# A change to a kernel

A Trainium2 kernel in raw Bass. Each change is traced through the code before it is run; then its result is given, and at the end why.

## The inputs

The reference program's inputs, by name, type and shape:

~~~text
L0_attn_a_x: float32 [8, 256, 128]
L0_attn_a_Mq: float32 [128, 512]
L0_attn_a_Mk: float32 [128, 512]
L0_attn_a_Mv: float32 [128, 128]
L0_attn_b_wq: float32 [128, 128]
L0_attn_b_w_down: float32 [128, 64]
L0_attn_b_wk_up: float32 [64, 128]
L0_attn_b_wv_up: float32 [64, 128]
L0_attn_b_wo: float32 [128, 128]
L0_ffn_w_gate: float32 [128, 8]
L0_ffn_b_gate: float32 [8]
L0_ffn_W1: float32 [8, 128, 512]
L0_ffn_b1: float32 [8, 512]
L0_ffn_W2: float32 [8, 512, 128]
L0_ffn_b2: float32 [8, 128]
~~~

## The kernel

This version passes the check below. Parts that the changes do not touch are left out, as marked.

~~~python
from contextlib import ExitStack
import numpy as np
import concourse.bass as bass
from concourse import mybir
ALU = mybir.AluOpType
ACT = mybir.ActivationFunctionType
AX = mybir.AxisListType
F32 = mybir.dt.float32
BF16 = mybir.dt.bfloat16
I32 = mybir.dt.int32
U32 = mybir.dt.uint32
P = 128
D = 128
B = 8
T = 256
NT = B * T // P
EPS = 1e-5
HA = 8
KA = 64
VA = D // HA
RT = T // HA
SCALE_A = 1.0 / 8.0
NE = 8
MLP = 512
MC = MLP // P
SLOTS = NT + NE - 1
REGION = NT * P
ROWS = NE * REGION + (SLOTS - NT) * P
HB = 16
DB = D // HB
LAT = 64
PAGE = 32
NPG = T // PAGE
SCALE_B = float(1.0 / np.sqrt(np.float32(DB)))
MASKED = -1e30
class Chain:
    def __init__(self, eng, sem):
        self.eng, self.sem, self.base, self.k = eng, sem, 0, 0
    def inc(self, ins):
        ins.then_inc(self.sem, 1)
        self.k += 1
    def wait(self):
        self.eng.wait_ge(self.sem, self.base + self.k)
    def link(self, ins):
        self.inc(ins)
        self.wait()
    def restart(self, base):
        self.base, self.k = base, 0
def build(nc, x_in, Mq_in, Mk_in, Mv_in, wq_in, wdown_in, wkup_in, wvup_in, wo_in,
          wg_in, bg_in, W1_in, b1_in, W2_in, b2_in, cst_in, sel_in, out, xs_dram):
    with ExitStack() as ctx:
        def sb(name, shape, dt=F32):
            return ctx.enter_context(nc.sbuf_tensor(name, shape, dt))
        def sem(name):
            return ctx.enter_context(nc.semaphore(name))
# ... lines 56 to 60 left out
        def const(name):
            a, b = CST[name]
            return cst[:, a:b]
# ... lines 64 to 72 left out
        QT = sb("QT", [P, 2, HA, P])
        keys = sb("keys", [P, 2 * 2 * 4 * HA * RT])
        KH = keys[:, 0:2 * 4 * HA * RT].rearrange("p (a s j i) -> p a s j i", a=2, s=4, i=RT)
        Va = sb("Va", [P, 2, 2, HA * VA])
        E = sb("E", [P, 4, 2, 2, T])
# ... lines 78 to 81 left out
        OT = sb("OT", [P, 2, 2, 4, RT])
# ... lines 83 to 135 left out
        ms = sb("ms", [P, 2, 2, 24], BF16)
        mT = sb("mT", [24, 2, T], BF16)
        rsum = sb("rsum", [P, 2, HB])
        OTb = vs[:, :, :, :, :].rearrange("p s h c n -> p (s h c n)").rearrange(
# ... lines 140 to 147 left out
        pb = [ctx.enter_context(nc.psum_tensor(f"bank{i}", [P, 512], F32)) for i in range(4)]
        S4 = ctx.enter_context(nc.psum_tensor("S4", [P, 4, 512], F32))
        S = [S4[:, 0:2, :], S4[:, 2:4, :]]
# ... lines 151 to 178 left out
        bs = {k: sem(f"b_{k}") for k in
              ("const", "chain0", "zero", "xb", "p1", "latT", "turnq", "p2", "turnk", "v", "vb", "chain", "split", "rep", "tq", "qT", "tk",
               "kT", "kTa", "s", "max", "mchain", "ms", "mt", "mT", "mrow0", "mrow1", "st", "exp", "pv", "ot", "on", "rsum", "att",
               "at", "attT", "y", "x")}
        b_loaded = sem("b_loaded")
# ... lines 184 to 195 left out
        def own(n, c):
            return n == 3 or (n == 1 and isinstance(c, int) and c >= B - 2)
        def normed(n, c, p):
            if own(n, c):
                return yg[:, 2 * c:2 * c + 2, :]
            return xnb[:, p, :, :]
        def waits(eng, s, value):
            if not isinstance(value, int) or value > 0:
                eng.wait_ge(s, value)
        def live(tile):
            return not isinstance(tile, int) or 0 <= tile < SLOTS
        def there(b):
            return not isinstance(b, int) or 0 <= b < B
        def b_rounds(eng, round_):
            for b in (-1, 0):
                round_(b, b % 2)
            with eng.Fori(0, 2) as h:
                round_(h * 2 + 1, 1)
                round_(h * 2 + 2, 0)
            for b in range(5, B + 1):
                round_(b, b % 2)
        def router_at(b, point):
            return {(5, 0): 1, (6, 0): 2, (7, 0): 3, (7, 1): 4, (7, 2): 5, (7, 3): 6, (8, 0): 7}.get(
                (b, point) if isinstance(b, int) else None)
        def b_parts(eng, chain, p, k):
            def part(i, k):
                m = ((0, 2, 5), (0, 1, 4))[i][k]
                return (qs, ks)[i][:, p, :, :, 8 * m:8 * m + 8].rearrange("p u h d -> p (u h) d")
            def view(t, i):
                return t[:, i, :, :].rearrange("p u (h d) -> p (u h) d", d=DB)
# ... lines 226 to 238 left out
        def slot_steps(eng, step, last):
            held = None
            for s in range(-1, 3):
                held = step(s, s % 2, held)
            each = 6
            with eng.Fori(0, (SLOTS - 5) // each) as k:
                held = None
                for i in range(each):
                    held = step(k * each + (3 + i), (3 + i) % 2, held)
            held = None
            for s in range(SLOTS - 2, last + 1):
                held = step(s, s % 2, held)
# ... lines 251 to 253 left out
        def _(sp):
# ... lines 255 to 280 left out
                def load(s, par):
                    at = sp.value_load(row[0:1, bass.ds(s, 1)], min_val=0, max_val=ROWS - P)
                    waits(sp, f["xt"], s - 1)
                    sp.dma_start(xg[:, par, :], xs_dram[bass.ds(at, P), :]).then_inc(f[f"in{par}"], 16)
# ... lines 285 to 290 left out
            def b_maxima_rows():
                for b in range(B):
                    for i in range(2):
                        sp.wait_ge(bs["mT"], b * 2 + i + 1)
                        for h in range(2):
                            for k in range(3):
                                r = 64 * h + 56 + k
                                j = (h * 3 + k) * 4
                                sp.dma_start(qT[r:r + 1, b % 2, 4 * i:4 * i + 4, :], mT[j:j + 4, i, :]
                                             ).then_inc(bs[f"mrow{i}"], 16)
            ffn_loads(0)
# ... lines 302 to 322 left out
        def _(dve):
            def norm_stats(n, c, p):
                s = norm[n]
                for u in range(2):
                    dve.bn_stats(stat[:, p, u, :], x[:, bass.ds(c * 2 + u, 1), :].squeeze(1)).then_inc(s["stats"], 1)
                dve.wait_ge(s["stats"], c * 2 + 2)
                dve.sem_inc(s["go"], 1)
                for u in range(2):
                    last = dve.bn_aggr(mv[:, p, u, :], stat[:, p, u, :])
                last.then_inc(s["mv"], 1)
            def norm_apply(n, c, p):
                s = norm[n]
                dve.wait_ge(s["rstd"], c + 1)
                if own(n, c):
                    if n == 1:
                        dve.wait_ge(copied, len(copies))
                elif isinstance(c, int) and c < 2:
                    if n > 0:
                        dve.wait_ge(norm[n - 1]["xt"], B)
                        if n == 2:
                            dve.wait_ge(ffn[0][f"scat{p}"], 16 * (NT // 2 - 2))
                else:
                    dve.wait_ge(s["xt"], c - 1)
                    if n % 2:
                        dve.wait_ge(ffn[n // 2][f"scat{p}"], (c - p) * 16)
                for u in range(2):
                    last = dve.tensor_scalar(normed(n, c, p)[:, u, :], x[:, bass.ds(c * 2 + u, 1), :].squeeze(1),
                                             mv[:, p, u, 0:1], rstd[:, p, u:u + 1], ALU.subtract, ALU.mult)
                last.then_inc(s["xn"], 1)
            def route_logits(n, c, p, bank):
# ... lines 353 to 356 left out
                chain.link(dve.tensor_tensor(lg[:, :, :], bank[:, 0:2 * NE].rearrange("p (t e) -> p t e", e=NE),
                                             bg[:, :].unsqueeze(1).to_broadcast([P, 2, NE]), ALU.add))
                chain.link(dve.tensor_reduce(lmax[:, :], lg[:, :, :], AX.X, ALU.max))
                lmb = lmax[:, :].unsqueeze(2).to_broadcast([P, 2, NE])
                chain.inc(dve.tensor_tensor(lsub[:, bass.ds(c * 2, 2), :], lg[:, :, :], lmb, ALU.subtract))
                chain.link(dve.tensor_tensor(cand[:, :, :], lg[:, :, :], lmb, ALU.is_equal))
                chain.link(dve.tensor_tensor(cand[:, :, :], cand[:, :, :],
                                             const("order").unsqueeze(1).to_broadcast([P, 2, NE]), ALU.mult))
                chain.link(dve.tensor_reduce(cmax[:, :], cand[:, :, :], AX.X, ALU.max))
                chain.link(dve.tensor_tensor(onehot[:, :, :], cand[:, :, :],
                                             cmax[:, :].unsqueeze(2).to_broadcast([P, 2, NE]), ALU.is_equal))
# ... lines 368 to 384 left out
            def router_first(n, h):
                if there(h - 2): route_logits(n, h - 2, h % 2, pb[3])
            def router_second(n, h):
                if there(h - 2): route_places(n, h - 2, h % 2, pb[3])
            def a_norm(c):
                if there(c): norm_apply(0, c, c % 2)
                if there(c + 1):
                    dve.wait_ge(x_loaded[(c + 1) // 2], 16)
                    norm_stats(0, c + 1, (c + 1) % 2)
# ... lines 394 to 401 left out
            def a_evacuate(b, p, i):
                dve.wait_ge(a_proj, b * 5 + 2 * i + 1)
                evacuate_a(dve, p, i, 0).then_inc(a_evd, 1)
            def a_step(b, hp, p, lag, nxt):
                g = b * 4 + hp
                dve.wait_ge(a_scores, g + 1)
                dve.tensor_reduce(nmax[:, hp, :], S4[:, 2 * (hp % 2):2 * (hp % 2) + 2, :]
                                  .rearrange("p h (c q) -> p h c q", c=2), AX.X, ALU.max,
                                  negate=True).then_inc(a_max, 1)
                if nxt and hp < 3:
# ... lines 412 to 418 left out
                if isinstance(b, int) and 4 * b + hp + 2 < B:
# ... lines 420 to 422 left out
                    norm_apply(0, 4 * b + hp + 2, hp % 2)
                if hp == 0 and there(b - 3):
                    route_logits(0, b - 3, 1 - p, pb[3])
                if hp == 1:
                    if there(b - 3): route_places(0, b - 3, 1 - p, pb[3])
                if hp == 2:
                    if there(b - 1): dve.wait_ge(a_x, b)
                    if there(b - 2): norm_apply(1, b - 2, p)
                    if there(b - 1):
                        norm_stats(1, b - 1, 1 - p)
            def a_recip(g, q):
                dve.wait_ge(a_exp, g + 1)
                dve.reciprocal(rden[:, q, :], den[:, q, :]).then_inc(a_rden, 1)
            def a_outT(g, q):
                dve.wait_ge(a_av, g + 1)
                dve.tensor_copy(OT[:, :, :, q, :], pb[2][:, 0:128].rearrange("p (h j i) -> p h j i", h=2, j=2)
                                ).then_inc(a_ot, 1)
            def a_add(b, bank=pb[3]):
                dve.wait_ge(a_f, b + 1)
                xs = x[:, bass.ds(b * 2, 2), :]
                dve.tensor_tensor(xs, xs, bank[:, 0:256].rearrange("p (h c) -> p h c", h=2), ALU.add
                                  ).then_inc(a_x, 1)
# ... lines 445 to 492 left out
            def ffn_weights(n):
                f = ffn[n]
                chain = Chain(dve, f["chain"])
                chain.restart(9)
                dve.wait_ge(f["exp"], 2)
                chain.link(dve.tensor_reduce(route_p[:, 1, :], lexp[:, :, :], AX.X, ALU.add))
                chain.link(dve.reciprocal(route_p[:, 0, :], route_p[:, 1, :]))
# ... lines 500 to 524 left out
            def ffn_add(n, c):
                f = ffn[n]
                dve.wait_ge(gathered[c], 32 * n + 32)
                for t in (2 * c, 2 * c + 1):
                    dve.scalar_tensor_tensor(out=x[:, t, :], in0=yg[:, t, :], scalar=route_p[:, 0, t:t + 1],
                                             in1=x[:, t, :], op0=ALU.mult, op1=ALU.add).then_inc(f["x"], 1)
# ... lines 531 to 548 left out
            def b_kT(b, p, i):
                dve.wait_ge(bs["tk"], b * 2 + i + 1)
                src = pb[0][0:64, :].bitcast(BF16).rearrange("p (n t) -> p n t", n=4)
                dve.tensor_copy(kT[0:64, p, 4 * i:4 * i + 4, 0, :], src).then_inc(bs["kT"], 1)
            def b_repeat(b, p):
                dve.wait_ge(bs["split"], b + 1)
                waits(dve, bs["tk"], b * 2 - 2)
                for t, hi, mid in ((qs, (0, 1), (2, 3)), (ks, (0, 2), (1, 3))):
                    v = t[:, p, :, :, :].rearrange("p u h c -> p (u h) c")
                    dst = v[:, :, 8 * hi[1]:8 * hi[1] + 32].rearrange("p n (m d) -> p n m d", d=8)[:, :, 0:4:3, :]
                    dve.tensor_copy(dst, v[:, :, 0:8].unsqueeze(2).to_broadcast([P, 2 * HB, 2, 8]))
                    last = dve.tensor_copy(v[:, :, 8 * mid[1]:8 * mid[1] + 8], v[:, :, 8 * mid[0]:8 * mid[0] + 8])
                last.then_inc(bs["rep"], 1)
            def b_max(b, q):
                if q % 2 == 0:
                    waits(dve, bs["ms"], 2 * b - 1 + q // 2)
                for d in range(2):
                    h0 = 4 * q + 2 * d
                    dve.wait_ge(bs["s"], (b * 4 + q) * 3 + d + 1)
                    dve.tensor_reduce(nm[:, 1, h0:h0 + 2], pb[2 + d][:, :].rearrange("p (h k) -> p h k", h=2),
                                      AX.X, ALU.max, negate=True).then_inc(bs["max"], 1)
                dve.wait_ge(bs["s"], (b * 4 + q) * 3 + 3)
                dve.tensor_reduce(nm[:, 0, 4 * q:4 * q + 4], S4[:, 3, :].rearrange("p (h k) -> p h k", h=4),
                                  AX.X, ALU.max, negate=True).then_inc(bs["max"], 1)
            def b_normal(b, u):
                dve.wait_ge(bs["on"], b * 2 + u + 1)
                o = pb[1][:, :].rearrange("p (h r) -> p h r", r=32)
                dve.reciprocal(rsum[:, u, :], o[:, :, DB]).then_inc(bs["rsum"], 1)
                dve.wait_ge(bs["rsum"], b * 2 + u + 1)
                waits(dve, bs["at"], b)
                dve.tensor_tensor(att[:, u, :].rearrange("p (h d) -> p h d", d=DB), o[:, :, 0:DB],
                                  rsum[:, u, :].unsqueeze(2).to_broadcast([P, HB, DB]), ALU.mult
                                  ).then_inc(bs["att"], 1)
            def b_turn_q(b):
                dve.wait_ge(bs["p1"], b + 1)
                if not isinstance(b, int) or b > 1:
                    dve.wait_ge(bs["split"], b)
                b_turn(b, 0, lambda u: pb[0][:, u * D:(u + 1) * D], bs["turnq"])
            def b_turn_k(b):
                dve.wait_ge(bs["p2"], b + 1)
                b_turn(b, 1, lambda u: pb[0][:, 2 * u * D:(2 * u + 1) * D], bs["turnk"])
            def b_round(b, p):
                n, nn, nnn, l = there(b + 1), there(b + 2), there(b + 3), there(b - 1)
                if isinstance(b, int) and b == 5:
                    dve.wait_ge(bs["x"], 4)
                    for c in range(2):
                        norm_stats(3, c, c)
                b_router(b, 0, (6, 7), router_first)
                if isinstance(b, int) and b == 7:
                    dve.wait_ge(bs["x"], 6)
                    norm_stats(3, 4, 0)
                    b_router(b, 0, (7,), router_second)
                if n: b_kT(b + 1, 1 - p, 0)
                if isinstance(b, int) and b == 5:
                    norm_apply(3, 0, 0)
                if isinstance(b, int) and b in (5, 6):
                    norm_stats(3, b - 3, (b - 3) % 2)
                if l: b_normal(b - 1, 0)
                if isinstance(b, int) and b == 7:
                    norm_apply(3, 4, 0)
                b_router(b, 0, (5, 6), router_second)
                b_router(b, 1, (7,), router_first)
                if n: b_max(b + 1, 0)
                if n: b_max(b + 1, 1)
                if n: b_kT(b + 1, 1 - p, 1)
                if isinstance(b, int) and b == 7:
                    norm_stats(3, 5, 1)
                if l: b_normal(b - 1, 1)
                if isinstance(b, int) and b == 7:
                    norm_apply(3, 5, 1)
                b_router(b, 1, (7,), router_second)
                if isinstance(b, int) and b == 8:
                    norm_apply(3, 6, 0)
                b_router(b, 2, (7,), router_first)
                if n:
                    dve.wait_ge(bs["mt"], b * 2 + 3)
                    waits(dve, bs["mrow0"], (b + 1) * 96)
                    dve.tensor_copy(mT[:, 0, :], pb[2][0:24, 0:P].bitcast(BF16)).then_inc(bs["mT"], 1)
                    b_max(b + 1, 2)
                if nn: b_repeat(b + 2, p)
                if nnn: b_turn_q(b + 3)
                if l:
                    dve.wait_ge(bs["at"], b)
                    dve.tensor_copy(attT[:, :, :], pb[1][:, 0:T].rearrange("p (u t) -> p u t", u=2)
                                    ).then_inc(bs["attT"], 1)
                b_router(b, 0, (8,), router_first)
                b_router(b, 2, (7,), router_second)
                b_router(b, 3, (7,), router_first)
                if n: b_max(b + 1, 3)
                if nnn: b_turn_k(b + 3)
                if l:
                    dve.wait_ge(bs["y"], b)
                    xs = x[:, bass.ds((b - 1) * 2, 2), :]
                    dve.tensor_tensor(xs, xs, pb[1][:, 0:T].rearrange("p (u c) -> p u c", u=2), ALU.add
                                      ).then_inc(bs["x"], 1)
                if isinstance(b, int) and b >= 7:
                    dve.wait_ge(bs["x"], b)
                    norm_stats(3, b - 1, (b - 1) % 2)
                b_router(b, 3, (7,), router_second)
                b_router(b, 0, (8,), router_second)
                if isinstance(b, int) and b in (5, 6):
                    for c in ((1, 2) if b == 5 else (3,)):
                        norm_apply(3, c, c % 2)
            def b_router(b, point, rounds, what):
                if isinstance(b, int) and b in rounds:
                    what(1, router_at(b, point))
            chain0 = Chain(dve, bs["chain0"])
            for c in range(B + 1):
                if c < B:
                    ffn_add(0, c)
                    dve.wait_ge(ffn[0]["x"], 2 * c + 2)
                    norm_stats(2, c, c % 2)
                if c > 0:
                    norm_apply(2, c - 1, (c - 1) % 2)
                if c == 2: b_turn_q(0)
                if c == 3:
                    b_turn_k(0)
                    dve.wait_ge(bs["turnk"], 1)
                if c in (4, 5, 6): b_parts(dve, chain0, 0, c - 4)
                if c == 5: b_turn_q(1)
                if c == 6: b_turn_k(1)
            dve.sem_inc(bs["split"], 1)
            b_repeat(0, 0)
            b_rounds(dve, b_round)
            norm_apply(3, B - 1, 1)
            for h in range(B, B + 2):
                router_first(1, h)
                router_second(1, h)
            dve.wait_ge(ffn[1]["chain1"], 7 * B)
            dve.sem_inc(ffn[1]["exp"], 1)
            ffn_table(1)
            ffn_weights(1)
# ... lines 681 to 684 left out
        def _(act):
            def norm_out(n, c, p, bank):
                s = norm[n]
                act.wait_ge(s["xt"], c + 1)
                if n % 2:
                    dst = xnTb[:, p, :, :]
                elif c < 2:
                    dst = xb[:, c, :].rearrange("p (u t) -> p u t", u=2)
                else:
                    dst = xnT[:, 2 * c:2 * c + 2, :]
                act.copy(dst, bank[:, 0:T].rearrange("p (t c) -> p t c", t=2)).then_inc(s["xnT"], 1)
            norm_out(0, 0, 0, pb[2])
            norm_out(0, 1, 1, pb[3])
            def a_evacuate(b, p, i):
                act.wait_ge(a_proj, b * 5 + 2 * i + 2)
                evacuate_a(act, p, i, 1).then_inc(a_eva, 1)
            def a_step(b, hp, p, lag, nxt):
# ... lines 702 to 712 left out
                if nxt and hp < 2:
                    a_evacuate(b + 1, 1 - p, hp)
                if hp == 3 and there(b - 2):
                    norm_out(1, b - 2, p, pb[3])
                if isinstance(b, int) and 4 * b + hp + 2 < B:
# ... lines 718 to 735 left out
            def ffn_exp(n):
                f = ffn[n]
                act.wait_ge(f["exp"], 1)
                act.activation(lexp[:, :, :], lsub[:, :, :], ACT.Exp).then_inc(f["exp"], 1)
            def ffn_tiles(n):
                f = ffn[n]
                def step(s, par, held):
                    if live(s - 3):
                        at = act.value_load(row[0:1, bass.ds(s - 3, 1)], min_val=0, max_val=ROWS - P)
                    if live(s - 1):
                        act.wait_ge(f["ht"], s)
                        waits(act, f["y"], s - 2)
                        act.activation(hT[:, 1 - par, :, :], S4[:, 3 - par, :].rearrange("p (c t) -> p c t", c=MC),
                                       ACT.Relu).then_inc(f["hT"], 1)
                    if live(s - 3):
                        act.wait_ge(f["yo"], s - 2)
                        act.dma_start(xs_dram[bass.ds(at, P), :], yo[:, 1 - par, :]
                                      ).then_inc(f[f"out{1 - par}"], 16)
                slot_steps(act, step, SLOTS + 2)
            norm_out(1, 6, 0, pb[1])
            norm_out(1, 7, 1, pb[1])
            ffn_exp(0)
            ffn_tiles(0)
            def b_latent(b):
                act.wait_ge(bs["p1"], b + 1)
                waits(act, bs["p2"], b)
                act.copy(latT[:, :], pb[0][0:LAT, T:2 * T]).then_inc(bs["latT"], 1)
            def b_v(b, p):
                act.wait_ge(bs["p2"], b + 1)
                src = pb[0][:, :].rearrange("p (u i h d) -> p u i h d", u=2, i=2, d=DB)
                waits(act, bs["vb"], b - 1)
                act.copy(vst[:, p, :, :].rearrange("p u (h d) -> p u h d", d=DB), src[:, :, 1, :, :]).then_inc(bs["v"], 1)
            def b_qT(b, p, i):
                act.wait_ge(bs["tq"], b * 2 + i + 1)
                src = pb[0][:, :].bitcast(BF16).rearrange("p (n t) -> p n t", n=4)
                act.copy(qT[:, p, 4 * i:4 * i + 4, :], src).then_inc(bs["qT"], 1)
            def b_kT(b, p, i):
                act.wait_ge(bs["tk"], b * 2 + i + 1)
                src = pb[0][64:128, :].bitcast(BF16).rearrange("p (n t) -> p n t", n=4)
                act.copy(kT[64:128, p, 4 * i:4 * i + 4, 1, :], src).then_inc(bs["kTa"], 1)
            def b_exp(b, q):
                act.wait_ge(bs["st"], b * 4 + q + 1)
                waits(act, bs["pv"], b * 4 + q - 1)
                act.activation(Eb[:, q % 2, :, :], S4[:, 0:3, :], ACT.Exp, scale=SCALE_B).then_inc(bs["exp"], 1)
            def b_outT(b, p, q):
                act.wait_ge(bs["pv"], b * 4 + q + 1)
                act.copy(OTb[:, p, q, :], pb[1][:, 0:T]).then_inc(bs["ot"], 1)
            def b_round(b, p):
                n, nnn, c, l = there(b + 1), there(b + 3), there(b), there(b - 1)
                if n: b_qT(b + 1, 1 - p, 0)
                if router_at(b, 0) == 3: b_router(b, 0)
                if l: b_outT(b - 1, 1 - p, 3)
                if router_at(b, 0) in (2, 7): b_router(b, 0)
                if n: b_kT(b + 1, 1 - p, 0)
                if c: b_exp(b, 0)
                if router_at(b, 0) == 1: b_router(b, 0)
                b_router(b, 1)
                if n: b_qT(b + 1, 1 - p, 1)
                if c: b_exp(b, 1)
                if c: b_outT(b, p, 0)
                if n: b_kT(b + 1, 1 - p, 1)
                if c: b_exp(b, 2)
                b_router(b, 2)
                if nnn: b_latent(b + 3)
                if c: b_outT(b, p, 1)
                if nnn: b_v(b + 3, 1 - p)
                if c: b_outT(b, p, 2)
                if c: b_exp(b, 3)
                b_router(b, 3)
                if n:
                    act.wait_ge(bs["mt"], b * 2 + 4)
                    waits(act, bs["mrow1"], (b + 1) * 96)
                    act.copy(mT[:, 1, :], pb[2][0:24, 0:P].bitcast(BF16)).then_inc(bs["mT"], 1)
            def b_router(b, point):
                h = router_at(b, point)
                if h is not None:
                    norm_out(3, h - 1, (h - 1) % 2, pb[2])
            for c in range(B):
                norm_out(2, c, c % 2, pb[2 + c % 2])
                if c in (0, 2): b_latent(c // 2)
                if c in (1, 4): b_v(c // 3, c // 3)
            b_rounds(act, b_round)
            norm_out(3, B - 1, 1, pb[2])
            ffn_exp(1)
            ffn_tiles(1)
        @block.gpsimd
        def _(pool):
            pool.memset(zeros[:, :], 0.0).then_inc(pool_const, 1)
            pool.memset(consts[:, 0, :], EPS).then_inc(pool_const, 1)
            pool.memset(consts[:, 1, :], -0.5).then_inc(pool_const, 1)
            pool.memset(sofar[:, :], 0.0).then_inc(pool_const, 1)
            pool.memset(xnT[:, NT:NT + 2, :], 0.0).then_inc(pool_const, 1)
            pool.wait_ge(pool_const, 5)
            def inverse_deviation(n, c, p):
                s = norm[n]
                pool.wait_ge(s["mv"], c + 1)
                pool.tensor_tensor(rstd[:, p, :], mv[:, p, :, 1], consts[:, 0, :], ALU.add).then_inc(s["vareps"], 1)
                pool.wait_ge(s["vareps"], c + 1)
                pool.tensor_tensor(rstd[:, p, :], rstd[:, p, :], consts[:, 1, :], ALU.pow).then_inc(s["rstd"], 1)
            def scatter(n, c, p):
                f = ffn[n]
                pool.wait_ge(f["pos"], c + 1)
                pool.sem_inc(f["go"], 1)
                for u in range(2):
                    place = pos[:, 2 * c + u:2 * c + u + 1] if own(2 * n + 1, c) else posb[:, p, u:u + 1]
                    pool.indirect_dma_start(out=xs_dram, out_offset=bass.IndirectOffsetOnAxis(place, 0),
                                            in_=normed(2 * n + 1, c, p)[:, u, :], in_offset=None).then_inc(f[f"scat{p}"], 16)
            for c in range(3):
                inverse_deviation(0, c, c % 2)
            pool.memset(Vb[:, :, :, :, :], 0.0).then_inc(bs["const"], 1)
            pool.wait_ge(bs["const"], 1)
            pool.memset(Vb[:, :, :, :, DB:DB + 1], 1.0).then_inc(bs["const"], 1)
            def a_stage(b, p):
                pool.tensor_tensor(xb[:, p, :].rearrange("p (u t) -> p u t", u=2), xnT[:, bass.ds(b * 2, 2), :],
                                   zeros[:, :].unsqueeze(1).to_broadcast([P, 2, P]), ALU.add).then_inc(a_xb, 1)
            def a_values(g, q, p, reuse):
                pool.wait_ge(a_rden, g + 1)
                if reuse:
                    pool.wait_ge(a_av, g - 3)
                v = Va[:, p, :, :].unsqueeze(1).to_broadcast([P, 2, 2, HA * VA])
                r = rden[:, q, :].rearrange("p (h c) -> p h c", h=2).unsqueeze(3).to_broadcast([P, 2, 2, HA * VA])
                pool.tensor_tensor(vs[:, q, :, :, :], v, r, ALU.mult).then_inc(a_vs, 1)
            def a_batch(b, p, lag, ahead):
                for hp in range(4):
# ... lines 860 to 868 left out
                    a_values(b * 4 + hp, hp, p, lag)
                    if hp == 1 and there(b - 3):
                        scatter(0, b - 3, 1 - p)
                    if hp == 2 and there(b - 1):
                        inverse_deviation(1, b - 1, 1 - p)
            for b in range(3):
# ... lines 875 to 888 left out
            def gather(n, c):
                f = ffn[n]
                for t in (2 * c, 2 * c + 1):
                    pool.indirect_dma_start(out=yg[:, t, :], out_offset=None, in_=xs_dram,
                                            in_offset=bass.IndirectOffsetOnAxis(pos[:, t:t + 1], 0)
                                            ).then_inc(gathered[c], 16)
            def all_out(n):
                f = ffn[n]
                pool.wait_ge(f["out0"], 16 * ((SLOTS + 1) // 2))
                pool.wait_ge(f["out1"], 16 * (SLOTS // 2))
            all_out(0)
            for c in range(B + 1):
                if c < B:
                    gather(0, c)
                if c > 0:
                    inverse_deviation(2, c - 1, (c - 1) % 2)
            def b_stage(b, p):
                pool.tensor_tensor(xb[:, p, :].rearrange("p (u t) -> p u t", u=2), xnT[:, bass.ds(b * 2, 2), :],
                                   zeros[:, :].unsqueeze(1).to_broadcast([P, 2, P]), ALU.add).then_inc(bs["xb"], 1)
            def b_split(b, p):
                chain = Chain(pool, bs["chain"])
                chain.restart((b - 1) * 9)
                pool.wait_ge(bs["turnq"], b + 1)
                pool.wait_ge(bs["turnk"], b + 1)
                if isinstance(b, int) and b == 1:
                    pool.wait_ge(bs["split"], 1)
                waits(pool, bs["tk"], b * 2 - 2)
                for k in range(3):
                    b_parts(pool, chain, p, k)
                assert chain.k == 9
                pool.sem_inc(bs["split"], 1)
            def b_maxima(b, i):
                chain = Chain(pool, bs["mchain"])
                chain.restart((b * 2 + i) * 4)
                pool.wait_ge(bs["max"], b * 12 + 6 * i + 6)
                waits(pool, bs["mt"], b * 2 + i - 1)
                def half(t):
                    return t[:, :, 8 * i:8 * i + 8].rearrange("p u (n h) -> p u n h", h=2)
                parts = ms[:, i, :, :].rearrange("p u (h k n) -> p u n h k", h=2, k=3)
                chain.link(pool.tensor_tensor(parts[:, :, :, :, 0], half(nm), zeros[:, 0:16].rearrange(
                    "p (u n h) -> p u n h", u=2, h=2), ALU.add))
                chain.inc(pool.tensor_tensor(half(nmr), half(nm), parts[:, :, :, :, 0], ALU.subtract))
                chain.link(pool.tensor_tensor(parts[:, :, :, :, 1], half(nm), parts[:, :, :, :, 0], ALU.subtract))
                chain.link(pool.tensor_tensor(parts[:, :, :, :, 2], half(nmr), parts[:, :, :, :, 1], ALU.subtract))
                pool.sem_inc(bs["ms"], 1)
            def b_place_v(b, p):
                pool.wait_ge(bs["v"], b + 1)
                waits(pool, bs["pv"], b * 4 - 4)
                z = zeros[:, :].rearrange("p (h d) -> p h d", d=DB)
                for u in range(2):
                    last = pool.tensor_tensor(Vb[:, p, u, :, 0:DB], vst[:, p, u, :].rearrange("p (h d) -> p h d", d=DB), z,
                                              ALU.add)
                last.then_inc(bs["vb"], 1)
            def b_round(b, p):
                if isinstance(b, int) and b == 5:
                    for c in range(2):
                        inverse_deviation(3, c, c)
                if there(b + 1):
                    b_place_v(b + 1, 1 - p)
                if there(b + 2):
                    b_split(b + 2, p)
                if isinstance(b, int) and b in (5, 6):
                    inverse_deviation(3, b - 3, (b - 3) % 2)
                if there(b + 1):
                    b_maxima(b + 1, 0)
                if there(b + 4):
                    pool.wait_ge(bs["latT"], b + 3)
                    b_stage(b + 4, p)
                if there(b + 1):
                    b_maxima(b + 1, 1)
                if isinstance(b, int) and b == 6:
                    scatter(1, 0, 0)
                if isinstance(b, int) and b == 7:
                    inverse_deviation(3, 4, 0)
                    scatter(1, 1, 1)
                    inverse_deviation(3, 5, 1)
                    for c in (2, 3):
                        scatter(1, c, c % 2)
                    inverse_deviation(3, 6, 0)
                    scatter(1, 4, 0)
                if isinstance(b, int) and b == 8:
                    inverse_deviation(3, 7, 1)
                    scatter(1, 5, 1)
            pool.wait_ge(norm[2]["xnT"], B)
            pool.wait_ge(bs["latT"], 1)
            b_stage(2, 0)
            b_rounds(pool, b_round)
            for c in (6, 7):
                scatter(1, c, c % 2)
            all_out(1)
            for c in range(B):
                gather(1, c)
        @block.tensor
        def _(pe):
            def norm_transpose(n, c, p, bank):
                s = norm[n]
                pe.wait_ge(s["xn"], c + 1)
                if n % 2 == 0 and not (n == 0 and c < 2):
                    waits(pe, s["xnT"], c - (0 if n == 0 else 1))
                for u in range(2):
                    last = pe.transpose(bank[:, u * P:(u + 1) * P], normed(n, c, p)[:, u, :], ident)
                last.then_inc(s["xt"], 1)
            def logits(n, c, p, bank):
                pe.wait_ge(norm[2 * n + 1]["xnT"], c + 1)
                for u in range(2):
                    last = pe.matmul(bank[:, u * NE:(u + 1) * NE], xnTb[:, p, u, :], wg[:, :], start=True, stop=True)
                last.then_inc(ffn[n]["logits"], 1)
            def ranks(n, c, bank):
                f = ffn[n]
                pe.wait_ge(f["counts"], c + 1)
                waits(pe, f["chain2"], c * 5)
                pe.matmul(bank[:, 2 * NE:3 * NE], const("ones"), sofar[:, :], start=True, stop=False)
                pe.matmul(bank[:, 2 * NE:3 * NE], const("before"), pair[:, :], start=False, stop=True
                          ).then_inc(f["rank"], 1)
            def totals(n):
                f = ffn[n]
                pe.wait_ge(f["chain2"], 5 * B)
                pe.matmul(pb[3][:, 3 * NE:4 * NE], const("ones"), sofar[:, :], start=True, stop=True
                          ).then_inc(f["totals"], 1)
# ... lines 1008 to 1010 left out
            def a_project(b, p, i, free):
# ... lines 1012 to 1016 left out
                for bank in range(2 if i < 2 else 1):
# ... lines 1018 to 1022 left out
                    if i < 2:
                        M = (Mq, Mk)[i]
# ... lines 1025 to 1038 left out
            def a_values_out(g, q):
                pe.wait_ge(a_vs, g + 1)
                for h in range(2):
                    for c in range(2):
                        for jp in range(4):
                            last = pe.matmul(pb[2][32 * jp:32 * jp + 32, 64 * h:64 * h + 64],
                                             vs[:, q, h, c, 32 * jp:32 * jp + 32],
                                             E[:, q, h, c, 64 * jp:64 * jp + 64], start=(c == 0), stop=(c == 1))
                last.then_inc(a_av, 1)
            def a_final(b, bank=pb[3]):
                pe.wait_ge(a_ot, b * 4 + 4)
                for h in range(2):
                    for jj in range(2):
                        last = pe.matmul(bank[:, h * P:(h + 1) * P], OT[:, h, jj, :, :],
                                         const("pick")[:, jj * P:(jj + 1) * P], start=(jj == 0), stop=(jj == 1))
                last.then_inc(a_f, 1)
            def a_step(b, hp, p, lag, nxt):
# ... lines 1056 to 1067 left out
                last.then_inc(a_scores, 1)
                if hp == 0 and there(b - 3): logits(0, b - 3, 1 - p, pb[3])
                if hp == 1 and there(b - 3): ranks(0, b - 3, pb[3])
                if hp == 3 and there(b - 2):
                    pe.wait_ge(a_x, b)
                    norm_transpose(1, b - 2, p, pb[3])
                if nxt and hp < 3:
                    a_project(b + 1, 1 - p, hp, True)
                if hp == 2 and lag:
                    if there(b - 3):
                        pe.wait_ge(ffn[0]["pos"], b - 2)
                    if isinstance(b, int) and b == 1:
# ... lines 1080 to 1138 left out
                                  ).then_inc(f["h"], 1)
                    if live(s - 1):
                        pe.wait_ge(f["hb"], s)
                        waits(pe, f["hT"], s - 2)
                        for c in range(MC):
                            last = pe.transpose(S4[:, 3 - par, c * P:(c + 1) * P],
                                                hb[:, 1 - par, c * P:(c + 1) * P], ident)
                        last.then_inc(f["ht"], 1)
                    if live(s - 2):
                        pe.wait_ge(f["hT"], s - 1)
                        waits(pe, f["yo"], s - 3)
                        for c in range(MC):
                            last = pe.matmul(pb[1 + par][:, 0:D], hT[:, par, c, :],
                                             W2[:, bass.ds(e2, 1), c, :].squeeze(1), start=(c == 0), stop=(c == MC - 1))
                        last.then_inc(f["y"], 1)
                    return e, before
                slot_steps(pe, step, SLOTS + 1)
            ffn_tiles(0)
            def b_q(b, p):
                if isinstance(b, int) and b < 2:
                    pe.wait_ge(norm[2]["xnT"], b + 1)
                else:
                    pe.wait_ge(bs["xb"], b - 1)
                for u in range(2):
                    pe.matmul(pb[0][:, u * D:(u + 1) * D], xb[:, p, u * P:(u + 1) * P], wq[:, :], start=True, stop=True)
                pe.matmul(pb[0][0:LAT, T:2 * T], wdown[:, :], xb[:, p, :], start=True, stop=True).then_inc(bs["p1"], 1)
            def b_kv(b):
                pe.wait_ge(bs["latT"], b + 1)
                pe.wait_ge(bs["turnq"], b + 1)
                for u in range(2):
                    last = pe.matmul(pb[0][:, 2 * u * D:2 * (u + 1) * D], latT[:, u * P:(u + 1) * P], wkv[:, :],
                                     start=True, stop=True)
                last.then_inc(bs["p2"], 1)
            def b_transpose(src, p, i, done):
                dst = pb[0][:, :].bitcast(BF16)
                for n in range(4):
                    for u in range(2):
                        last = pe.transpose(dst[:, n * T + u * P:n * T + (u + 1) * P],
                                            src[:, p, u, 2 * (4 * i + n):2 * (4 * i + n) + 2, :]
                                            .rearrange("p h c -> p (h c)"), identb[:, :])
                last.then_inc(done, 1)
            def b_tq(b, p, i):
                if i == 0:
                    pe.wait_ge(bs["rep"], b + 1)
                b_transpose(qs, p, i, bs["tq"])
            def b_tk(b, p, i):
                pe.wait_ge(bs["qT"], b * 2 + i + 1)
                b_transpose(ks, p, i, bs["tk"])
            def b_scores(b, p, q):
                if q % 2 == 0:
                    pe.wait_ge(bs["qT"], b * 2 + 1 + q // 2)
                    kT_there(b, q // 2)
                if q % 2 == 0:
                    waits(pe, bs["mT"], b * 2 + q // 2)
                before = (b * 4 + q) * 3 - 2
                for d in range(2):
                    n = 2 * q + d
                    waits(pe, bs["max"], before + d)
                    pe.matmul(pb[2 + d][:, :], qT[:, p, n, P:T], kT[:, p, n, :, :], start=True, stop=True
                              ).then_inc(bs["s"], 1)
                waits(pe, bs["max"], before + 2)
                for d in range(2):
                    n = 2 * q + d
                    last = pe.matmul(S4[:, 3, d * T:(d + 1) * T], qT[:, p, n, 0:P], kT[:, p, n, :, 0:P],
                                     start=True, stop=True)
                last.then_inc(bs["s"], 1)
            def kT_there(b, i):
                pe.wait_ge(bs["kT"], b * 2 + i + 1)
                pe.wait_ge(bs["kTa"], b * 2 + i + 1)
            def b_scoresT(b, p, q):
                if q % 2 == 0:
                    pe.wait_ge(bs[f"mrow{q // 2}"], (b + 1) * 96)
                waits(pe, bs["exp"], b * 4 + q)
                for d in range(2):
                    for h in range(2):
                        n = 2 * q + d
                        pe.matmul(S4[:, d, h * T:(h + 1) * T], kT[:, p, n, h, 0:P], qT[:, p, n, :], start=True, stop=True)
                        last = pe.matmul(S4[:, 2, (2 * d + h) * P:(2 * d + h + 1) * P], kT[:, p, n, h, P:T],
                                         qT[:, p, n, P:T], start=True, stop=True)
                last.then_inc(bs["st"], 1)
            def b_mt(b, i):
                pe.wait_ge(bs["ms"], b * 2 + i + 1)
                for u in range(2):
                    last = pe.transpose(pb[2][0:24, 0:P].bitcast(BF16)[:, u * P:(u + 1) * P], ms[:, i, u, :], identb[:, :])
                last.then_inc(bs["mt"], 1)
            def b_values(b, p, q):
                if q == 0:
                    pe.wait_ge(bs["vb"], b + 1)
                pe.wait_ge(bs["exp"], b * 4 + q + 1)
                for h in range(4):
                    pe.matmul(pb[1][32 * h:32 * h + 32, 0:T], Vb[:, p, 0, 4 * q + h, :],
                              Eb[:, q % 2, h // 2, (h % 2) * T:(h % 2 + 1) * T], start=True, stop=False)
                for h in range(4):
                    last = pe.matmul(pb[1][32 * h:32 * h + 32, P:T], Vb[:, p, 1, 4 * q + h, :],
                                     Eb[:, q % 2, 2, h * P:(h + 1) * P], start=False, stop=True)
                last.then_inc(bs["pv"], 1)
            def b_natural(b, p, u):
                if u == 0:
                    pe.wait_ge(bs["ot"], b * 4 + 4)
                for q in range(4):
                    last = pe.transpose(pb[1][:, q * P:(q + 1) * P], OTb[:, p, q, u * P:(u + 1) * P], ident)
                last.then_inc(bs["on"], 1)
            def b_round(b, p):
                n, nn, nnn, c, l = there(b + 1), there(b + 2), there(b + 3), there(b), there(b - 1)
                if n:
                    if nn:
                        pe.wait_ge(bs["turnk"], b + 3)
                        pe.wait_ge(bs["v"], b + 3)
                    else:
                        kT_there(b, 1)
                    b_tq(b + 1, 1 - p, 0)
                b_router(b, 0, (7,), router_first)
                if l:
                    waits(pe, bs["x"], b - 1)
                    b_values(b - 1, 1 - p, 3)
                b_router(b, 0, (6,), router_first)
                if n: b_tk(b + 1, 1 - p, 0)
                if c: b_scoresT(b, p, 0)
                b_router(b, 0, (7,), router_second)
                b_router(b, 0, (5,), router_first)
                if l: b_natural(b - 1, 1 - p, 0)
                b_router(b, 1, (7,), router_first)
                b_router(b, 0, (5, 6), router_second)
                if n and router_at(b, 0) is not None:
                    pe.wait_ge(norm[3]["xnT"], router_at(b, 0))
                    waits(pe, ffn[1]["pos"], router_at(b, 0) - 1)
                if n:
                    b_scores(b + 1, 1 - p, 0)
                    b_tq(b + 1, 1 - p, 1)
                if c: b_scoresT(b, p, 1)
                if n: b_scores(b + 1, 1 - p, 1)
                if c:
                    waits(pe, bs["att"], b * 2 - 1)
                    b_values(b, p, 0)
                if n: b_tk(b + 1, 1 - p, 1)
                if l:
                    if c: pe.wait_ge(bs["ot"], b * 4 + 1)
                    else: pe.wait_ge(bs["att"], b * 2 - 1)
                    b_natural(b - 1, 1 - p, 1)
                b_router(b, 1, (7,), router_second)
                if c: b_scoresT(b, p, 2)
                b_router(b, 2, (7,), router_first)
                if n:
                    b_mt(b + 1, 0)
                    b_scores(b + 1, 1 - p, 2)
                if nnn: b_q(b + 3, 1 - p)
                if c:
                    if l: pe.wait_ge(bs["att"], b * 2)
                    else: pe.wait_ge(bs["ot"], b * 4 + 1)
                    b_values(b, p, 1)
                if l:
                    pe.wait_ge(bs["att"], b * 2)
                    if c: pe.wait_ge(bs["ot"], b * 4 + 2)
                    for u in range(2):
                        last = pe.transpose(pb[1][:, u * P:(u + 1) * P], att[:, u, :], ident)
                    last.then_inc(bs["at"], 1)
                b_router(b, 2, (7,), router_second)
                if n: b_scores(b + 1, 1 - p, 3)
                if nnn: b_kv(b + 3)
                if l and c: pe.wait_ge(bs["attT"], b)
                if c:
                    pe.wait_ge(bs["ot"], b * 4 + 2)
                    b_values(b, p, 2)
                    b_scoresT(b, p, 3)
                    pe.wait_ge(bs["ot"], b * 4 + 3)
                b_router(b, 3, (7,), router_first)
                b_router(b, 0, (8,), router_first)
                if l:
                    if not c: pe.wait_ge(bs["attT"], b)
                    for u in range(2):
                        last = pe.matmul(pb[1][:, u * D:(u + 1) * D], attT[:, u, :], wo[:, :], start=True, stop=True)
                    last.then_inc(bs["y"], 1)
                if n: b_mt(b + 1, 1)
                b_router(b, 3, (7,), router_second)
                b_router(b, 0, (8,), router_second)
            def router_first(h):
                if h in (1, 2):
                    pe.wait_ge(bs["max"], 12 * (h + 5))
                if h in (1, 2, 3):
                    pe.wait_ge(bs["mT"], 2 * (h + 5))
                if h == 2:
                    pe.wait_ge(pool_const, 6)
                if there(h - 2):
                    waits(pe, ffn[1]["pos"], h - 2)
                    logits(1, h - 2, h % 2, pb[3])
                if there(h - 1):
                    waits(pe, norm[3]["xnT"], h - 1)
                    norm_transpose(3, h - 1, (h - 1) % 2, pb[2])
            def router_second(h):
                if there(h - 2):
                    ranks(1, h - 2, pb[3])
            def b_router(b, point, rounds, what):
                if isinstance(b, int) and b in rounds:
                    what(router_at(b, point))
            pe.wait_ge(b_loaded, 80)
            pe.wait_ge(bs["const"], 2)
            pe.wait_ge(copied, len(copies))
            pe.wait_ge(bs["zero"], 1)
            for c in range(B):
                norm_transpose(2, c, c % 2, pb[2 + c % 2])
                if c == 0: b_q(0, 0)
                if c == 1: b_kv(0)
                if c == 2:
                    pe.wait_ge(bs["turnk"], 1)
                    pe.wait_ge(bs["v"], 1)
                    b_q(1, 1)
                if c == 4:
                    b_kv(1)
            b_rounds(pe, b_round)
            for h in range(B, B + 2):
                router_first(h)
                router_second(h)
            totals(1)
            ffn_tiles(1)
def _constants():
    i = np.arange(P)
# ... lines 1355 to 1363 left out
    cols["order"] = np.tile(NE - np.arange(NE), (P, 1))
    cols["region"] = np.tile(REGION * np.arange(NE), (P, 1))
    cols["steps"] = np.tile(P * np.arange(NT), (P, 1))
    cols["slots"] = np.tile(np.arange(SLOTS), (P, 1))
# ... lines 1368 to 1370 left out
def _select():
    page = np.arange(T)[:, None] // PAGE
    pages = np.arange(NPG)[None, :]
    zero = np.zeros((T, 8))
    qmask = np.concatenate([np.where(page < pages, MASKED, 0.0), zero], 1)
    kmask = np.concatenate([page == pages, zero], 1)
    kmask[:, NPG:NPG + 3] = 1.0
    return np.concatenate([m for c in (qmask, kmask) for m in (c[:P], c[P:])], 1).astype(np.float32)
CST, NCST = {}, 0
# ... lines 1380 to 1382 left out
_INS = ["L0_attn_a_x", "L0_attn_a_Mq", "L0_attn_a_Mk", "L0_attn_a_Mv", "L0_attn_b_wq", "L0_attn_b_w_down",
        "L0_attn_b_wk_up", "L0_attn_b_wv_up", "L0_attn_b_wo", "L0_ffn_w_gate", "L0_ffn_b_gate", "L0_ffn_W1",
        "L0_ffn_b1", "L0_ffn_W2", "L0_ffn_b2"]
def kernel(**inputs):
# ... lines 1387 to 1392 left out
    args = [nc.dram_tensor(n, a.shape, mybir.dt.from_np(a.dtype), kind="ExternalInput").ap()
            for n, a in arrays.items()]
    out = nc.dram_tensor("out_0", (B, T, D), F32, kind="ExternalOutput").ap()
    xs = nc.dram_tensor("slots", (ROWS, D), F32).ap()
# ... lines 1397 to 1400 left out
~~~

## The check

Each version is built for the chip and then run in the instruction-level simulator with its race detector on. The run must end, and the outputs must be finite and agree with the reference within bounds. A version can fail by a data race, a semaphore race, a deadlock, NaN or inf, wrong values, a read of memory that it has not written, or a refusal by the build. The simulator fills memory that was never written with NaN and refuses most reads of bytes that still belong to an earlier tile.

## Change 1, to the kernel above

~~~diff
--- before.py
+++ after.py
@@ -620,12 +620,12 @@
                 if isinstance(b, int) and b == 8:
                     norm_apply(3, 6, 0)
                 b_router(b, 2, (7,), router_first)
+                if n: b_max(b + 1, 2)
+                if nn: b_repeat(b + 2, p)
                 if n:
                     dve.wait_ge(bs["mt"], b * 2 + 3)
                     waits(dve, bs["mrow0"], (b + 1) * 96)
                     dve.tensor_copy(mT[:, 0, :], pb[2][0:24, 0:P].bitcast(BF16)).then_inc(bs["mT"], 1)
-                    b_max(b + 1, 2)
-                if nn: b_repeat(b + 2, p)
                 if nnn: b_turn_q(b + 3)
                 if l:
                     dve.wait_ge(bs["at"], b)
@@ -798,9 +798,9 @@
                 b_router(b, 2)
                 if nnn: b_latent(b + 3)
                 if c: b_outT(b, p, 1)
+                if c: b_exp(b, 3)
                 if nnn: b_v(b + 3, 1 - p)
                 if c: b_outT(b, p, 2)
-                if c: b_exp(b, 3)
                 b_router(b, 3)
                 if n:
                     act.wait_ge(bs["mt"], b * 2 + 4)
@@ -943,14 +943,13 @@
                 if isinstance(b, int) and b == 5:
                     for c in range(2):
                         inverse_deviation(3, c, c)
-                if there(b + 1):
-                    b_place_v(b + 1, 1 - p)
                 if there(b + 2):
                     b_split(b + 2, p)
+                if there(b + 1):
+                    b_maxima(b + 1, 0)
+                    b_place_v(b + 1, 1 - p)
                 if isinstance(b, int) and b in (5, 6):
                     inverse_deviation(3, b - 3, (b - 3) % 2)
-                if there(b + 1):
-                    b_maxima(b + 1, 0)
                 if there(b + 4):
                     pool.wait_ge(bs["latT"], b + 3)
                     b_stage(b + 4, p)
@@ -1188,8 +1187,8 @@
                 if q % 2 == 0:
                     pe.wait_ge(bs["qT"], b * 2 + 1 + q // 2)
                     kT_there(b, q // 2)
-                if q % 2 == 0:
-                    waits(pe, bs["mT"], b * 2 + q // 2)
+                if q % 3 == 0:
+                    waits(pe, bs["mT"], b * 2 + q // 3)
                 before = (b * 4 + q) * 3 - 2
                 for d in range(2):
                     n = 2 * q + d
@@ -1218,6 +1217,8 @@
                 last.then_inc(bs["st"], 1)
             def b_mt(b, i):
                 pe.wait_ge(bs["ms"], b * 2 + i + 1)
+                if i == 0:
+                    pe.wait_ge(bs["max"], (b * 4 + 2) * 3 + 1)
                 for u in range(2):
                     last = pe.transpose(pb[2][0:24, 0:P].bitcast(BF16)[:, u * P:(u + 1) * P], ms[:, i, u, :], identb[:, :])
                 last.then_inc(bs["mt"], 1)
@@ -1278,9 +1279,7 @@
                 b_router(b, 1, (7,), router_second)
                 if c: b_scoresT(b, p, 2)
                 b_router(b, 2, (7,), router_first)
-                if n:
-                    b_mt(b + 1, 0)
-                    b_scores(b + 1, 1 - p, 2)
+                if n: b_scores(b + 1, 1 - p, 2)
                 if nnn: b_q(b + 3, 1 - p)
                 if c:
                     if l: pe.wait_ge(bs["att"], b * 2)
@@ -1293,13 +1292,15 @@
                         last = pe.transpose(pb[1][:, u * P:(u + 1) * P], att[:, u, :], ident)
                     last.then_inc(bs["at"], 1)
                 b_router(b, 2, (7,), router_second)
-                if n: b_scores(b + 1, 1 - p, 3)
+                if c: b_scoresT(b, p, 3)
+                if n:
+                    b_mt(b + 1, 0)
+                    b_scores(b + 1, 1 - p, 3)
                 if nnn: b_kv(b + 3)
                 if l and c: pe.wait_ge(bs["attT"], b)
                 if c:
                     pe.wait_ge(bs["ot"], b * 4 + 2)
                     b_values(b, p, 2)
-                    b_scoresT(b, p, 3)
                     pe.wait_ge(bs["ot"], b * 4 + 3)
                 b_router(b, 3, (7,), router_first)
                 b_router(b, 0, (8,), router_first)
~~~

### Trace

1. Hunks, in order.
 - DVE `b_round`: `b_max(b + 1, 2)` and `b_repeat(b + 2, p)` move ahead of the `mT[:, 0, :]` copy. Touched: pb[2], pb[3], S4 bank 3, nm, qs/ks, mT; semaphores max, rep, mT.
 - ACT: `b_exp(b, 3)` moves ahead of `b_v(b + 3)` and `b_outT(b, p, 2)`. Touched: S4 banks 0-2, Eb[1], vst, OTb.
 - Pool: `b_split`, then `b_maxima(.,0)`, then `b_place_v`, then the deviations.
 - PE `b_scores`: the mT wait is at q=0 and q=3 (`q // 3`) instead of 0 and 2.
 - PE `b_mt`: for i=0 an extra wait on max.
 - PE `b_round`: `b_mt(b+1,0)` moves behind scores q=2, just before scores q=3.
 - PE `b_round`: `b_scoresT(b,p,3)` moves ahead of those two.

2. Write n for b+1. Does scores q=2 overwrite pb[2] too early, having lost its mT wait? The wait guarded the maxima transposes in pb[2], which now come later. Its remaining guard for d=0 is `max >= (4n+2)*3-2 = 12n+4`. That is b_max(n,1) d=0, the last reader of pb[2]. For d=1 the value is 12n+5, and for S4 bank 3 it is 12n+6. The three increments per q run in that order on one FIFO engine, so these count exactly the reads. Closed.

3. Does `b_mt(n,0)` then overwrite scores q=2 before the row maximum is taken? The new wait is `(b * 4 + 2) * 3 + 1` with b=n: 12n+7. b_max(n,2) makes 12n+7 with its d=0 read of pb[2]. For n=0 this is 7, for n=4 it is 55, for n=7 it is 91; b_max(7,2) raises max from 90 to 91 first. DVE may still be reading pb[3], another bank. The transpose therefore starts after the last reader of pb[2]. Closed by that added line.

4. Does scores q=3 destroy the transposed maxima before DVE copies them? `waits(pe, bs["mT"], b * 2 + q // 3)` at q=3 gives 2n+1. DVE's copy for n is that increment: n=0 gives 1, n=7 gives 15. At q=0 it is 2n, the previous batch's ACT copy of the second half, as before. At q=3 the max guards are 12n+7, 12n+8, 12n+9, all from b_max(n,2). Closed.

5. mT has two incrementing engines; can one wait be met by the wrong one? The DVE increment to 2n+1 follows `mt >= 2n+1`, hence b_mt(n,0), hence on PE scores(n,0), which waited for 2n. The ACT increment to 2n+2 follows `mt >= 2n+2`, hence b_mt(n,1), which is behind scores(n,3) and its wait for 2n+1. The counts are strictly ordered, and the SP waits see them in turn.

6. SP's `b_maxima_rows` writes rows 56-58 and 120-122 of `qT[.., 4 * i:4 * i + 4, :]` after mT. For i=0 these are n-slots 0-3, read by scores q=0 and 1. mT 2n+1 follows ms 2n+1, and Pool's b_maxima waits for `max >= 12n+6`, so both score sets were done. Scores q=2 and q=3 read slots 4-7, untouched by i=0. For i=1, mT 2n+2 follows max 12n+12. scoresT(n,0) waits for `mrow0 >= (n+1)*96`, six DMAs of 16 per batch. The mT tile itself is reused only after `mrow0 >= (b+1)*96`, still in front of the copy. Closed.

7. Deadlock on the DVE/PE exchange, in a middle round b=1 (n=2). DVE: b_max(2,2) needs scores(2,2), issued on PE before b_mt. b_repeat(3) needs split 4, Pool's b_split(3), now Pool's first work in the round; that waits for turnq and turnk 4 from DVE's previous round and tk 4 from PE's previous round. Then DVE waits for mt 5. PE, before b_mt(2,0), passes b_q(4), values(1,1), the att transposes and scoresT(1,3). Those need att from b_normal (earlier on DVE), `ot >= 6` from ACT b_outT(1,1), and exp 7 from b_exp(1,2). ACT reaches b_outT after b_latent(4), whose p1 comes from b_q(4), earlier on PE. ms 5 comes from Pool after max 30, from b_max(2,1), earlier on DVE. No edge points forward.

8. Edge rounds. b=-1: n=0, no scoresT; mT wait at q=0 is 0 and skipped, at q=3 is 1; b_mt waits for ms 1 and max 7. Pool's b_split(1) needs turnq and turnk 2 and split 1, supplied by DVE ahead of `b_rounds`. b=6: n=7, no b_repeat or turn; the copy follows b_max(7,2). b=7: no scores or mt at all; only scoresT(7,3) and b_exp(7,3) move. Fori values are affine expressions, and `q // 3` stays a Python int.

9. scoresT(b,3) earlier: it overwrites S4 banks 0-2. `waits(pe, bs["exp"], b * 4 + q)` is 4b+3, so b_exp(b,2) has read them. mrow1 was awaited at q=2, and no write to this parity of qT or kT comes until tq and tk of the next round, after it in PE order (the Trainium skill states that matmuls start and complete in program order).

10. b_exp(b,3) earlier on ACT: it waits for st 4b+4, from scoresT(b,3), and pv 4b+2, values(b,1), the last reader of Eb[1]. values(b,2) reads Eb[0], so there is no overlap. Could ACT block PE here? PE before scoresT(b,3) needs ot 4b+2, issued by ACT ahead of b_exp(b,3). In round 7 it also needs the router: ranks(1,3) waits on counts and chain2; parts of route_logits and the body of route_places are left out, but DVE's earlier router pieces and ACT's norm_out at point 2 precede the moved lines. After that, b_v(b+3) needs p2 from b_kv, reached on PE without it. b_kv needs latT, issued before, and turnq, from DVE after its mT copy.

11. b_v needs `vb >= b+2`: b_place_v(b+1) on Pool, now behind b_maxima(n,0). That needs only max 12n+6 and mt 2n-1, both earlier. b_place_v waits for v b+2 and pv 4b; values(b-1,3) sits at the start of PE's round, so Vb is free. values(n,0) of the next round waits for `vb`. The inverse deviations in rounds 5 and 6 move behind maxima 0. DVE's matching norm_stats comes before b_max, and its norm_apply for those chunks is at the round's end, so no circle forms. norm_apply(3,0) in round 5 depends on the deviations at Pool's round start, unmoved.

12. pb[1]: between the att transposes and values(b,2) PE now does scoresT, mt, scores and kv, none in pb[1]. `attT >= b` still precedes values(b,2), and DVE reaches the attT copy after turn_q(b+3), whose p1 is already issued. `ot >= 4b+3` still precedes the y matmul. b_outT(b,2) follows b_v on ACT, and b_v does not need values(b,2). Closed.

13. Nothing remains open. The riskiest access is the maxima transpose into pb[2], right behind scores q=2; `pe.wait_ge(bs["max"], (b * 4 + 2) * 3 + 1)` closes it on one side and the mT wait at q=3 on the other. The forecast is a pass, with residual doubt on the left-out lines of b_turn, b_parts and the route bodies.

Verdict before the run: it passes the check (chance of passing: 91 in 100).

### Result

The version passed the check. It also gave the right result on a Trainium2 chip.

## Why change 1 passed

A near version failed with a data race:

~~~text
PsumBankConflict: PSUM bank conflict (core 0): DVE READ(bank2) and the earlier PE WRITE(bank2) both use PSUM bank 2, partitions 0-31, and nothing orders them: the earlier instruction is PE instruction #1554 and engine DVE is only synchronized with PE instructions through #1546.
Prior Instruction I-7136 :  PE Matmult out=[dt.bfloat16@bank2_set+128:[[1024, 24], [1, 128]]] in=[dt.bfloat16@identb_set:[[128, 128], [1, 128]], dt.bfloat16@ms_set+24:[[96, 128], [1, 24]]] start_tensor_calc=True stop_tensor_calc=True is_transpose=True tile_size=(128, 32) tile_position=(0, 0)  update:S[b_mt]++1
[cut]
~~~

From that version to this one:

~~~diff
--- before.py
+++ after.py
@@ -1218,4 +1218,6 @@
             def b_mt(b, i):
                 pe.wait_ge(bs["ms"], b * 2 + i + 1)
+                if i == 0:
+                    pe.wait_ge(bs["max"], (b * 4 + 2) * 3 + 1)
                 for u in range(2):
                     last = pe.transpose(pb[2][0:24, 0:P].bitcast(BF16)[:, u * P:(u + 1) * P], ms[:, i, u, :], identb[:, :])
~~~

It holds because every new occupant of bank 2 waits for the last reader. `b_mt(n, 0)` now follows `b_scores(n, 1 - p, 2)`, whose d=0 matmul leaves scores in `pb[2]`, so the maxima transposes could overwrite them before DVE's `b_max(n, 2)` reads them. The added `pe.wait_ge(bs["max"], (b * 4 + 2) * 3 + 1)` asks for 12n+7, exactly the increment of that d=0 read. In the other direction `b_scores` q=3 waits for mT 2n+1, DVE's copy.

The near version differs only in lacking that wait for i=0. Its message names a PE transpose into bank 2 at `bank2_set+128`, reading `ms_set+24`, with `update:S[b_mt]++1`: this is the u=1 transpose of i=0. Nothing orders it with a DVE read of bank 2. The DVE instruction is not named; it is likely the d=0 `tensor_reduce` of `b_max(n, 2)`, since the mT copy waits for `bs["mt"]`.

The rule is from the PSUM page: two engines on one bank and quadrant at once collide. The message enforces it as an ordering demand. In the original kernel `b_mt(n, 0)` stood before scores q=2, which waited for mT at q=2, so no such wait was needed.

The trace in hindsight. The forecast was right. Step 3 decided it: the wait value 12n+7 (7, 55, 91 for n = 0, 4, 7) recounts correctly, and the near run shows what its absence does. Step 4 closes the other side.

Step 10 rested partly on the left-out lines of the route bodies, and step 13 kept doubt on `b_turn` and `b_parts`. The passing run settles both for the simulator, and the reported correct result covers that chip run.

To carry over. When a transpose into a shared PSUM bank is moved behind a matmul into the same bank, check that it waits, directly or through another engine's wait, for the other engine's read of that matmul's result, and that the next matmul there waits for the transpose's own reader.
